# A change to a kernel

A Trainium2 kernel in Tile. Each change is traced through the code before it is run; then its result is given, and at the end why.

## The reference

~~~python
import numpy as np
import jax
import jax.numpy as jnp
def _softmax(x, axis=-1):
    return jax.nn.softmax(x, axis=axis)
def _gelu(x):
    return jax.nn.gelu(x, approximate=True)
def _silu(x):
    return jax.nn.silu(x)
def _sigmoid(x):
    return jax.nn.sigmoid(x)
def _layernorm(x, axis=-1, eps=1e-05):
    m = jnp.mean(x, axis=axis, keepdims=True)
    v = jnp.var(x, axis=axis, keepdims=True)
    return (x - m) / jnp.sqrt(v + eps)
def _scatter_add(tgt, idx, src, axis=0):
    return tgt.at[idx].add(src)
def _segment_sum(src, seg, n):
    return jax.ops.segment_sum(src, seg, n)
kernel_name = 'mk_gnn_resnorm_d2_gnn_r16_177302'
def setup_inputs(seed: int=0):
    np.random.seed(seed)
    _w = jnp.asarray
    def _rec_inputs():
        import jax
        import jax.numpy as jnp
        _gk = jax.random.key(seed)
        x = -0.0001126 + 1 * jax.random.normal(jax.random.fold_in(_gk, 1), (6250, 256), jnp.float32)
        src = jax.random.randint(jax.random.fold_in(_gk, 2), (100000,), 0, 6250, jnp.int32)
        dst = jax.random.randint(jax.random.fold_in(_gk, 3), (100000,), 0, 6250, jnp.int32)
        _o = jnp.argsort(dst, stable=True)
        src = src[_o]
        dst = dst[_o]
        return (x, src, dst)
    x, src, dst = _rec_inputs()
    def _L0_gnn_setup():
        import jax, jax.numpy as jnp
        import numpy as np
        H, C = (4, 64)
        NEG_SLOPE = 0.2
        def _gatv2_layer(x, src, dst, n, Wl, Wr, att, b):
            xl = (x @ Wl).reshape(n, H, C)
            xr = (x @ Wr).reshape(n, H, C)
            e = jax.nn.leaky_relu(xl[src] + xr[dst], NEG_SLOPE)
            logits = jnp.einsum('ehc,hc->eh', e, att)
            m = jax.ops.segment_max(logits, dst, num_segments=n)
            ex = jnp.exp(logits - m[dst])
            denom = jax.ops.segment_sum(ex, dst, num_segments=n)
            alpha = ex / (denom[dst] + 1e-16)
            msg = xl[src] * alpha[:, :, None]
            out = jax.ops.segment_sum(msg, dst, num_segments=n)
            return out.reshape(n, H * C) + b
        key = jax.random.key(seed)
        ks = jax.random.split(key, 10)
        N, E, F = (1875, 30000, 256)
        x = jax.random.normal(ks[0], (N, F), dtype=jnp.float32)
        edge_index = jax.random.randint(ks[1], (2, E), 0, N, dtype=jnp.int64)
        s = 1.0 / np.sqrt(F)
        def w(k, shape):
            return jax.random.uniform(k, shape, jnp.float32, -s, s)
        return {'x': x, 'edge_index': edge_index, 'Wl1': w(ks[2], (F, H * C)), 'Wr1': w(ks[3], (F, H * C)), 'att1': w(ks[4], (H, C)), 'b1': jnp.zeros((H * C,), jnp.float32), 'Wl2': w(ks[5], (F, H * C)), 'Wr2': w(ks[6], (F, H * C)), 'att2': w(ks[7], (H, C)), 'b2': jnp.zeros((H * C,), jnp.float32)}
    _L0_gnn_all = _L0_gnn_setup()
    _L0_gnn_in = {k: v for k, v in _L0_gnn_all.items() if k in ('Wl1', 'Wr1', 'att1', 'b1', 'Wl2', 'Wr2', 'att2', 'b2')}
    del _L0_gnn_all
    def _L1_gnn_setup():
        import jax, jax.numpy as jnp
        import numpy as np
        ALPHA = 0.2
        N_NODES, N_EDGES, N_FEAT, N_HID, N_HEADS = (3125, 50000, 256, 32, 8)
        key = jax.random.key(seed)
        k_h, k_w, k_a, k_s, k_d = jax.random.split(key, 5)
        h = jax.random.normal(k_h, (N_NODES, N_FEAT), dtype=jnp.float32)
        W = jax.random.normal(k_w, (N_HEADS, N_FEAT, N_HID), dtype=jnp.float32) * 0.05
        a = jax.random.normal(k_a, (N_HEADS, 2 * N_HID), dtype=jnp.float32) * 0.05
        src = jax.random.randint(k_s, (N_EDGES,), 0, N_NODES, dtype=jnp.int32)
        dst = jax.random.randint(k_d, (N_EDGES,), 0, N_NODES, dtype=jnp.int32)
        return {'h': h, 'W': W, 'a': a, 'src': src, 'dst': dst}
    _L1_gnn_all = _L1_gnn_setup()
    _L1_gnn_in = {k: v for k, v in _L1_gnn_all.items() if k in ('W', 'a')}
    del _L1_gnn_all
    return {'x': x, 'src': src, 'dst': dst, 'L0_gnn_Wl1': _L0_gnn_in['Wl1'], 'L0_gnn_Wr1': _L0_gnn_in['Wr1'], 'L0_gnn_att1': _L0_gnn_in['att1'], 'L0_gnn_b1': _L0_gnn_in['b1'], 'L0_gnn_Wl2': _L0_gnn_in['Wl2'], 'L0_gnn_Wr2': _L0_gnn_in['Wr2'], 'L0_gnn_att2': _L0_gnn_in['att2'], 'L0_gnn_b2': _L0_gnn_in['b2'], 'L1_gnn_W': _L1_gnn_in['W'], 'L1_gnn_a': _L1_gnn_in['a']}
def reference(x, src, dst, L0_gnn_Wl1, L0_gnn_Wr1, L0_gnn_att1, L0_gnn_b1, L0_gnn_Wl2, L0_gnn_Wr2, L0_gnn_att2, L0_gnn_b2, L1_gnn_W, L1_gnn_a):
    import jax
    import jax.numpy as jnp
    def _L0_gnn_ref(x, edge_index, Wl1, Wr1, att1, b1, Wl2, Wr2, att2, b2):
        import jax, jax.numpy as jnp
        import numpy as np
        H, C = (4, 64)
        NEG_SLOPE = 0.2
        def _gatv2_layer(x, src, dst, n, Wl, Wr, att, b):
            xl = (x @ Wl).reshape(n, H, C)
            xr = (x @ Wr).reshape(n, H, C)
            e = jax.nn.leaky_relu(xl[src] + xr[dst], NEG_SLOPE)
            logits = jnp.einsum('ehc,hc->eh', e, att)
            m = jax.ops.segment_max(logits, dst, num_segments=n)
            ex = jnp.exp(logits - m[dst])
            denom = jax.ops.segment_sum(ex, dst, num_segments=n)
            alpha = ex / (denom[dst] + 1e-16)
            msg = xl[src] * alpha[:, :, None]
            out = jax.ops.segment_sum(msg, dst, num_segments=n)
            return out.reshape(n, H * C) + b
        n = x.shape[0]
        loops = jnp.arange(n, dtype=edge_index.dtype)
        src = jnp.concatenate([edge_index[0], loops])
        dst = jnp.concatenate([edge_index[1], loops])
        h = _gatv2_layer(x, src, dst, n, Wl1, Wr1, att1, b1)
        h = jax.nn.elu(h)
        h = _gatv2_layer(h, src, dst, n, Wl2, Wr2, att2, b2)
        return h
    def _L1_gnn_ref(h, W, a, src, dst):
        import jax, jax.numpy as jnp
        import numpy as np
        ALPHA = 0.2
        N_NODES, N_EDGES, N_FEAT, N_HID, N_HEADS = (3125, 50000, 256, 32, 8)
        N = h.shape[0]
        H, _, D = W.shape
        Wh = jnp.einsum('nf,hfd->hnd', h, W)
        a1, a2 = (a[:, :D], a[:, D:])
        s1 = jnp.einsum('hnd,hd->hn', Wh, a1)
        s2 = jnp.einsum('hnd,hd->hn', Wh, a2)
        e = jax.nn.leaky_relu(s1[:, src] + s2[:, dst], ALPHA)
        seg_max = jax.vmap(lambda x: jax.ops.segment_max(x, dst, num_segments=N))(e)
        ex = jnp.exp(e - seg_max[:, dst])
        denom = jax.vmap(lambda x: jax.ops.segment_sum(x, dst, num_segments=N))(ex)
        attn = ex / denom[:, dst]
        msg = attn[:, :, None] * Wh[:, src]
        out = jax.vmap(lambda m: jax.ops.segment_sum(m, dst, num_segments=N))(msg)
        return jnp.transpose(out, (1, 0, 2)).reshape(N, H * D)
    edge_index = jnp.stack([src, dst])
    x = _layernorm(x + _L0_gnn_ref(x, edge_index, L0_gnn_Wl1, L0_gnn_Wr1, L0_gnn_att1, L0_gnn_b1, L0_gnn_Wl2, L0_gnn_Wr2, L0_gnn_att2, L0_gnn_b2), axis=-1)
    x = _layernorm(x + _L1_gnn_ref(x, L1_gnn_W, L1_gnn_a, src, dst), axis=-1)
    return x
_drawn_inputs = setup_inputs
def setup_inputs(seed=0):
    import zlib
    import numpy as np
    out = dict(_drawn_inputs(seed))
    spreads = {'L0_gnn_b1': (0.0, 0.1), 'L0_gnn_b2': (0.0, 0.1)}
    factors = {'L0_gnn_Wr1': 36.158, 'L0_gnn_att1': 8.0, 'L0_gnn_Wr2': 64.0, 'L0_gnn_att2': 64.0}
    for name, (base, spread) in spreads.items():
        noise = np.random.default_rng([zlib.crc32(name.encode()), seed]).standard_normal(out[name].shape)
        drawn = base * np.exp(spread * noise) if base else spread * noise
        out[name] = jnp.asarray(drawn.astype(out[name].dtype))
    for name, factor in factors.items():
        out[name] = (out[name] * factor).astype(out[name].dtype)
    return out
~~~

## The kernel

This version passes the check below. Parts that the changes do not touch are left out, as marked.

~~~python
import math
from contextlib import ExitStack
import concourse.bass as bass
import concourse.tile as tile
from concourse import mybir
from concourse._compat import with_exitstack
# ... lines 7 to 12 stand in the diff
AX = mybir.AxisListType
PSUM = bass.MemoryType.PSUM
DRAM = bass.MemoryType.DRAM
P = 128
BIG = 1.5e38
SLOPE = 0.2
EPS = 1e-5
FAR = 1 << 20
RUNS = 64
EARLY = (14, 12, 11)
LATE = 4
def columns(E, N, NB):
# ... lines 25 to 35 left out
    for b in range(NB):
        most = P * b
        cols.append(next(
            c for c in range(199) if (over[c] + 3.5 * sd[c] <= most if b else over[c] < 0.01)
        ))
    low = max((c for c in range(199) if N - over[c] <= P // 4), default=0)
    high = next(c for c in range(199) if over[c] <= P // 4)
    pmf += [0.0] * 200
    held = next(
# ... lines 45 to 48 left out
    assert cols[1] <= held < cols[0]
    return cols, low, high, held
@with_exitstack
def tile_general_path(
# ... lines 53 to 60 left out
    b1: bass.AP,
# ... lines 62 to 68 left out
):
    nc = tc.nc
    N, F = x.shape
    E = src.shape[0]
    H2, D2 = att1.shape
    H1, _, D1 = w3.shape
    NB = -(-N // P)
    NP = NB * P
    assert F == 2 * P and N < NP
    T = 8
    KE = -(-E // (P * T)) * T
# ... lines 80 to 84 left out
    consts = ctx.enter_context(tc.tile_pool(name="consts", bufs=1))
    pairs_d = dram.tile([EP, 2], I32, name="pairs_d")
    last_d = dram.tile([NP, 1], I32, name="last_d")
# ... lines 88 to 98 left out
    nc.gpsimd.iota(diff, pattern=[[1, P]], base=0, channel_multiplier=-1,
                   allow_small_or_imprecise_dtypes=True)
# ... lines 101 to 103 left out
    nc.vector.tensor_scalar(above, diff, 0.0, None, op0=OP.is_gt)
    pos1 = consts.tile([P, 1], F32, name="pos1")
    nc.gpsimd.iota(pos1, pattern=[[0, 1]], base=1, channel_multiplier=1,
                   allow_small_or_imprecise_dtypes=True)
# ... lines 108 to 118 left out
    for i, (wl, wr) in enumerate(((wl1, wr1), (wl2, wr2))):
# ... lines 120 to 129 left out
    att = [spread(f"att{i}", a, [[1, F]]) for i, a in enumerate((att1, att2))]
    bias = [spread(f"bias{i}", b, [[1, F]]) for i, b in enumerate((b1, b2))]
    a_src = spread("a_src", a3[:, :D1], [[2 * D1, H1], [1, D1]])
    a_dst = spread("a_dst", a3[:, D1:], [[2 * D1, H1], [1, D1]])
    last_i = consts.tile([P, NB], I32, name="last_i")
    src_s = consts.tile([P, KE], I32, name="src_s")
    dst_s = consts.tile([P, KE], I32, name="dst_s")
# ... lines 137 to 166 left out
    with ExitStack() as es:
        one = es.enter_context(tc.tile_pool(name="sort_one", bufs=1))
        work = es.enter_context(tc.tile_pool(name="sort_work", bufs=2))
        dense = es.enter_context(tc.tile_pool(name="dense0", bufs=2))
        ps = es.enter_context(tc.tile_pool(name="sort_ps", bufs=1, space=PSUM))
# ... lines 172 to 174 left out
        for name, ap, pad in (("src_e", src, 0), ("dst_e", dst, N)):
            t = one.tile([P, KE], I32, name=name)
# ... lines 177 to 187 left out
        pairs = one.tile([P, KE, 2], I32, name="pairs")
# ... lines 189 to 192 left out
        part_i = one.tile([P, KE], I32, name="part_i")
# ... lines 194 to 196 left out
        part_h = one.tile([P, KE], I32, name="part_h")
        nc.vector.tensor_single_scalar(part_h, dst_e, 7, op=OP.logical_shift_right)
# ... lines 199 to 201 left out
        nc.gpsimd.iota(steps, pattern=[[1, P]], base=0, channel_multiplier=0,
                       allow_small_or_imprecise_dtypes=True)
        ones = one.tile([P, P], F32, name="ones")
        nc.vector.memset(ones, 1.0)
        def one_hots(g):
            s = slice(g * T, (g + 1) * T)
            oh_lo = work.tile([P, T, P], BF16, name="oh_lo")
            nc.vector.tensor_tensor(
                oh_lo, steps[:, None, :].to_broadcast([P, T, P]),
                lo[:, s].unsqueeze(2).to_broadcast([P, T, P]), op=OP.is_equal,
            )
            oh_hi = work.tile([P, T, NB], BF16, name="oh_hi")
            nc.vector.tensor_tensor(
                oh_hi, steps[:, None, :NB].to_broadcast([P, T, NB]),
                hi[:, s].unsqueeze(2).to_broadcast([P, T, NB]), op=OP.is_equal,
            )
            return oh_lo, oh_hi
        ph = ps.tile([P, NB], F32, name="ph")
        for g in range(NG):
            oh_lo, oh_hi = one_hots(g)
            for t in range(T):
                nc.tensor.matmul(ph, oh_lo[:, t, :], oh_hi[:, t, :],
                                 start=g == 0 and t == 0, stop=g == NG - 1 and t == T - 1)
        count = one.tile([P, NB], F32, name="count")
        nc.vector.tensor_copy(count, ph)
        pc = ps.tile([P, 2, NB], F32, name="ph")
        nc.tensor.matmul(pc[:, 0, :], ones, count, start=True, stop=True)
        nc.tensor.matmul(pc[:, 1, :], above, count, start=True, stop=True)
# ... lines 230 to 232 left out
        nc.vector.tensor_tensor_scan(upto, ones[:, :NB], block, 0.0, op0=OP.mult, op1=OP.add)
# ... lines 234 to 238 left out
        nc.vector.scalar_tensor_tensor(last, start[:, 0, :], -1.0, count, op0=OP.add, op1=OP.add)
        none = one.tile([P, NB], F32, name="none")
        nc.vector.tensor_scalar(none, count, 0.0, float(FAR), op0=OP.is_equal, op1=OP.mult)
# ... lines 242 to 245 left out
        last_t = one.tile([NB, P], I32, name="last_t")
# ... lines 247 to 249 left out
        for g in range(NG):
            s = slice(g * T, (g + 1) * T)
            oh_lo, oh_hi = one_hots(g)
            pa = ps.tile([P, T, P], BF16, name="pa")
            pn = ps.tile([P, T, NB], F32, name="pn")
            for t in range(T):
                nc.tensor.transpose(pa[:, t, :], oh_lo[:, t, :], identb)
                nc.tensor.matmul(pn[:, t, :], oh_lo[:, t, :], oh_hi[:, t, :], start=True, stop=True)
# ... lines 258 to 260 left out
            for t in range(T):
                to = start[:, t + 1, :] if t + 1 < T else after[:, 0, :]
                nc.vector.tensor_add(to, start[:, t, :], pn[:, t, :])
# ... lines 264 to 268 left out
            nc.vector.tensor_mul(picked, px, oh_hi)
            base = work.tile([P, T], F32, name="base")
            nc.vector.reduce_sum(base, picked, axis=AX.X)
            for t0 in range(0, T, 4):
# ... lines 273 to 276 left out
                for t in range(4):
                    c = g * T + t0 + t
                    equal = work.tile([P, P], F32, name="equal")
                    nc.vector.scalar_tensor_tensor(
                        equal, pk[:, t, :], key[:, c : c + 1], below,
                        op0=OP.is_equal, op1=OP.mult, accum_out=within[:, c : c + 1],
                    )
            place = work.tile([P, T], I32, name="place", bufs=4)
# ... lines 285 to 300 left out
        one = es.enter_context(tc.tile_pool(name="runs", bufs=1))
        ps = es.enter_context(tc.tile_pool(name="runs_ps", bufs=1, space=PSUM))
# ... lines 303 to 332 left out
        nc.vector.tensor_scalar(tail_node, t1, over, float(FAR), op0=OP.mult, op1=OP.add)
# ... lines 334 to 341 left out
        nc.vector.tensor_scalar(tail_to, t2, is_last, float(FAR), op0=OP.mult, op1=OP.add)
    def per_head(t, H, D):
        return t.rearrange("p (h d) -> p h d", h=H)
    def edge_phase(tag, H, D, tab_d, tab_w, other_d, other_w, acc_d, logits):
        W = H * (D + 1)
        S = T + 1
        with ExitStack() as es:
# ... lines 349 to 361 left out
            for g in range(NG):
# ... lines 363 to 399 left out
                for t in range(T):
                    c = g * T + t
                    nc.vector.scalar_tensor_tensor(
                        acc[:, t, :W], prev if t == 0 else acc[:, t - 1, :W], goes[:, c : c + 1],
                        msg[:, t, :], op0=OP.mult, op1=OP.add,
# ... lines 405 to 410 left out
            part = one.tile([P, W + H], F32, name="part")
            nc.vector.tensor_copy(part, acc[:, T - 1, :])
# ... lines 413 to 420 left out
            for h0 in range(0, H, 4):
                pt = ps.tile([P, 4, P], F32, name="pt")
                for h in range(4):
                    nc.tensor.transpose(
                        pt[:, h, :], part[:, W + h0 + h : W + h0 + h + 1].to_broadcast([P, P]), ident
# ... lines 426 to 434 left out
            nc.vector.tensor_sub(scales[:, 0, :], part[:, W:], whole[:, W:])
            nc.vector.tensor_sub(scales[:, 1, :], end[:, W:], whole[:, W:])
            nc.scalar.activation(scales, scales, AF.Exp)
            for i, t in enumerate((part, end)):
# ... lines 439 to 443 left out
            nc.tensor.matmul(pw, same, part[:, :W], start=True, stop=True)
# ... lines 445 to 460 left out
    def leaky(o, i):
        nc.vector.scalar_tensor_tensor(o, i, SLOPE, i, op0=OP.mult, op1=OP.max)
    def logits2(layer):
        def f(work, src_rows, dst_rows, to):
# ... lines 465 to 470 left out
            nc.vector.reduce_sum(to, z4, axis=AX.X)
        return f
    def logits1(work, src_rows, dst_rows, to):
        e = work.tile([P, T, H1], F32, name="e")
        nc.vector.tensor_add(e, src_rows[:, :, W1:], dst_rows)
        leaky(to, e)
    def gatv2_out(layer, work, i):
# ... lines 478 to 499 left out
        nc.vector.tensor_scalar(den, per_head(xl, H2, D2)[:, :, D2], 1e-16, None, op0=OP.add)
# ... lines 501 to 507 left out
    def layer_norm(work, o, t):
# ... lines 509 to 513 left out
        nc.vector.tensor_scalar(sd, mv[:, 1:2], EPS, None, op0=OP.add)
        nc.scalar.activation(sd, sd, AF.Sqrt)
        nc.vector.reciprocal(sd, sd)
        nc.vector.tensor_scalar(o, t, mv[:, 0:1], sd, op0=OP.subtract, op1=OP.mult)
    edge_phase("a", H2, D2, xl_d[0], W2, xr_d[0], F, acc2_d, logits2(0))
    with ExitStack() as es:
        work = es.enter_context(tc.tile_pool(name="node1", bufs=3))
        ps = es.enter_context(tc.tile_pool(name="node1_ps", bufs=2, space=PSUM))
        for i in range(NB):
# ... lines 523 to 527 left out
            nc.vector.scalar_tensor_tensor(h, neg, -1.0, h, op0=OP.add, op1=OP.add)
            tables2(1, work, ps, h, i)
    edge_phase("b", H2, D2, xl_d[1], W2, xr_d[1], F, acc2_d, logits2(1))
    with ExitStack() as es:
        work = es.enter_context(tc.tile_pool(name="node2", bufs=3))
        ps = es.enter_context(tc.tile_pool(name="node2_ps", bufs=2, space=PSUM))
        for i in range(NB):
# ... lines 535 to 544 left out
            for a, to in ((a_src, row[:, W1:]), (a_dst, s2)):
                prod = work.tile([P, F], F32, name="prod")
                nc.vector.tensor_mul(prod, pm[:, :F], a)
                nc.vector.reduce_sum(to, prod.rearrange("p (h d) -> p h d", h=H1), axis=AX.X)
# ... lines 549 to 569 left out
def kernel_body(
# ... lines 571 to 578 left out
    b1: bass.AP,
# ... lines 580 to 586 left out
):
    nc = tc.nc
    N, F = x.shape
    E = src.shape[0]
    NB = -(-N // P)
    NP = NB * P
    cols, low, high, held = columns(E, N, NB)
    CM = max(cols)
# ... lines 595 to 598 left out
    plan = ctx.enter_context(tc.tile_pool(name="plan", bufs=1))
    node_i = plan.tile([P, NB], I32, name="node_i")
    fits = plan.tile([P, 1], I32, name="fits")
    done = plan.tile([P, 1], I32, name="done")
# ... lines 603 to 610 left out
    near_d = dram.tile([NP, CM + F], F32, name="near_d")
    with tc.manual_schedule():
        make_plan(
            tc, x, src, dst, ((wl1, wr1, att1), (wl2, wr2, att2)), (b1, b2), w3, a3,
            cols, low, high, held, node_i, fits, ident, eps, nobody, att, wc, wh, fixed, xl1_d, near_d,
# ... lines 616 to 620 left out
    with tc.If(ok != 0):
        with tc.manual_schedule():
            tile_by_degree(
                tc, x, att1, b1, b2, w3, a3, out, [held] + cols[1:], node_i, near_d, ident, eps, nobody,
# ... lines 625 to 627 left out
    with tc.If(right == 0):
        tile_general_path(
            tc, x, src, dst, wl1, wr1, att1, b1, wl2, wr2, att2, b2, w3, a3, out,
        )
@with_exitstack
def make_plan(
    ctx, tc, x, src, dst, layers, biases, w3, a3, cols, low, high, held, node_i, fits, ident, eps, nobody,
    att, wc, wh, fixed, xl1_d, near_d,
):
    nc = tc.nc
    N, F = x.shape
    E = src.shape[0]
    NB = node_i.shape[1]
    NP = NB * P
    H2, D2 = att[0].shape[1], att[0].shape[2] - 1
# ... lines 643 to 650 stand in the diff
    assert (NP + 1) << SHIFT < 1 << 24 and NB % PART == 0
    by, down = next(
        (m, d) for d in range(24, 8, -1) for m in (-(-(1 << d) // NB),)
        if (NP - 1) * m < 1 << 24 and all(n * m >> d == n // NB for n in range(NP))
    )
    assert NP * by >> down >= P
    SEGS, STEP, BITS = 17, 3, 6
    LEAD = 1 << BITS - 1
    MEAN = E // N
    LONG = MEAN * (STEP - 1) + CM + 2 * LEAD - 1
    WIDE = CM + LEAD - 1
    assert (SEGS - 1) * STEP < NB <= SEGS * STEP
    one = ctx.enter_context(tc.tile_pool(name="plan_one", bufs=1))
# ... lines 664 to 667 left out
    hot = ctx.enter_context(tc.tile_pool(name="plan_hot", bufs=2))
    ps = ctx.enter_context(tc.tile_pool(name="plan_ps", bufs=1, space=PSUM))
    pst = ctx.enter_context(tc.tile_pool(name="table1_ps", bufs=2, space=PSUM))
    dram = ctx.enter_context(tc.tile_pool(name="list_dram", bufs=1, space=DRAM))
    list_d = dram.tile([-(-(LEAD + E) // LONG) * LONG + LONG], I32, name="list_d")
    def iota(name, shape, pattern, base=0, mult=0, dtype=F32):
        t = one.tile(shape, dtype, name=name)
        nc.gpsimd.iota(t, pattern=pattern, base=base, channel_multiplier=mult,
                       allow_small_or_imprecise_dtypes=True)
        return t
    def filled_tile(name, shape, value, dtype=F32):
        t = one.tile(shape, dtype, name=name)
# ... lines 680 to 693 left out
    def left(i, engine):
# ... lines 695 to 703 left out
        for c, prod in enumerate(prods):
# ... lines 705 to 709 left out
    def right(i):
# ... lines 711 to 713 left out
        nc.vector.tensor_scalar(att[i][:, :, :D2], raw3, 1.0 - SLOPE, None, op0=OP.mult)
        nc.vector.memset(wc[i][:, 1, :, :, D2:], 0.0)
        for c in range(2):
            wt3 = wts[1][:, c, :].rearrange("p (h d) -> p h d", h=H2)
            nc.vector.tensor_scalar(wc[i][:, 1, c, :, :D2], wt3, -1.0, None, op0=OP.mult)
# ... lines 719 to 721 left out
    assert P - 32 <= whole < P and NB - odd > PART
    assert whole == P - 1
# ... lines 724 to 726 left out
    group_of = {b: (j, b - b0, b1 - b0) for j, (b0, b1) in enumerate(groups) for b in range(b0, b1)}
    def load_x():
        for b0 in range(0, full_x, PART):
            nc.sync.dma_start(
                x_all[:, b0 : b0 + PART, :],
                bass.AP(tensor=x.tensor, offset=x.offset + b0 * F,
                        ap=[[NB * F, P], [F, PART], [1, F]]),
            )
        for b0 in range(full_x, NB, PART):
            for p0, p1 in ((0, whole // 16 * 16), (whole // 16 * 16, whole)):
                nc.sync.dma_start(
                    x_all[p0:p1, b0 : b0 + PART, :],
                    x[p0 * NB : p1 * NB, :].rearrange("(p b) f -> p b f", b=NB)[:, b0 : b0 + PART, :],
                )
            if b0 < odd:
                nc.sync.dma_start(
                    x_all[whole : whole + 1, b0:odd, :],
                    x[whole * NB + b0 : whole * NB + odd, :].unsqueeze(0),
# ... lines 745 to 748 left out
    def of_nodes(t, b0, b1):
        return t.rearrange("(p b) w -> p b w", b=NB)[:, b0:b1, :]
    kept = [0]
    def keep_x():
        b0, b1 = kept[0] * PART, (kept[0] + 1) * PART
        kept[0] += 1
        nc.sync.dma_start(of_nodes(near_d, b0, b1)[:, :, CM:], x_all[:, b0:b1, :])
# ... lines 756 to 762 left out
    def put_rows(j):
        b0, b1 = groups[j]
        rows = made.pop(j)[:, : b1 - b0, :]
        nc.scalar.copy(rows[:, :, W2], placed[0][:, b0:b1])
        nc.sync.dma_start(of_nodes(xl1_d[:NP], b0, b1), rows)
# ... lines 768 to 781 left out
    def tables(n):
        for i in range(at[0], min(NB, at[0] + n)):
            if i == 0:
                turn(0)
            if i + 1 < NB:
                turn(i + 1)
            table(i)
        at[0] = min(NB, at[0] + n)
    dst_e = one.tile([P, KE], I32, name="dst_e")
    next_e = one.tile([P, 1], I32, name="next_e")
# ... lines 792 to 805 left out
    load(0, "a")
    nc.scalar.preload_act_table_set("natural_log_exp_and_others")
    load_x()
    for _ in range(4):
        keep_x()
    make_identity(nc, ident)
    spot = iota("spot", [P, KE], [[1, KE]], base=1)
# ... lines 813 to 819 stand in the diff
    nc.scalar.dma_start(list_d[LEAD + E :].unsqueeze(0), nothing)
    nc.scalar.dma_start(
        list_d[LEAD : LEAD + E].rearrange("(a b) -> a b", a=a), src.rearrange("(a b) -> a b", a=a)
    )
    far = filled_tile("far", [P, CM], NP, I32)
    ranks = iota("ranks", [P, CM], [[1, CM]])
    usual = iota("usual", [P, SEGS * STEP], [[0, SEGS], [MEAN, STEP]], base=-LEAD)
    ones = filled_tile("ones_f", [P, P], 1.0)
    ones_b = filled_tile("ones_b", [P, P], 1.0, BF16)
    ones_k = filled_tile("ones_k", [P, 512], 1.0)
    steps = iota("steps_k", [P, KEYS, NB], [[1, KEYS], [0, NB]], dtype=BF16)
    nc.gpsimd.memset(eps, EPS)
    nc.gpsimd.memset(nobody, 0.0)
    nc.gpsimd.memset(nobody[:, 0, :W2].rearrange("p (h d) -> p h d", h=H2)[:, :, D2:], -BIG)
# ... lines 834 to 842 stand in the diff
        if b == NB or cols[b] != cols[b0]:
            nc.gpsimd.memset(most[:, b0:b], float(cols[b0]))
            b0 = b
    first = one.tile([P, KE], F32, name="first")
    nc.vector.memset(first[:, :1], 1.0)
    HALF = KE // 2
    HR = RUNS // 2
    edge = one.tile([P, 2, HR + 1], F32, name="edge")
    for h in range(2):
        nc.vector.memset(edge[:, h, :1], float(KE - h * HALF))
    above = one.tile([P, P], F32, name="above_f")
    nc.vector.tensor_scalar(above, diff, 0.0, None, op0=OP.is_gt)
    less = one.tile([P, P], BF16, name="less_b")
    nc.vector.tensor_scalar(less, diff, 0.0, -1.0, op0=OP.is_le, op1=OP.mult)
# ... lines 857 to 861 left out
    nc.vector.scalar_tensor_tensor(
        runs, dst_e, float(1 << SHIFT), spot, op0=OP.mult, op1=OP.add
    )
    nc.vector.tensor_mul(runs, runs, first)
    ends = one.tile([P, RUNS], F32, name="ends")
    for h, part_runs in enumerate((runs[:, HALF:], runs[:, :HALF])):
# ... lines 868 to 871 left out
    tables(8)
# ... lines 873 to 875 left out
    for k, b in enumerate(biases):
# ... lines 877 to 879 left out
    run_i = one.tile([P, RUNS], I32, name="run_i")
    nc.vector.tensor_scalar(run_i, ends, -1.0, None, op0=OP.add)
    part = one.tile([P, 3, RUNS], I32, name="part")
    nc.vector.tensor_single_scalar(part[:, 1, :], run_i, SHIFT, op=OP.logical_shift_right)
    nc.vector.tensor_single_scalar(part[:, 0, :], part[:, 1, :], float(by), op=OP.mult)
    nc.vector.tensor_single_scalar(part[:, 0, :], part[:, 0, :], down, op=OP.logical_shift_right)
    nc.vector.scalar_tensor_tensor(
# ... lines 887 to 910 stand in the diff
                             start=g == 0 and t == 0, stop=g == RUNS // T - 1 and t == T - 1)
        if g + 1 < RUNS // T:
            tables(1)
    count = one.tile([P, NB], F32, name="count")
    nc.vector.tensor_copy(count, ph)
    total = one.tile([P, 1], F32, name="total")
    nc.vector.reduce_sum(total, count, axis=AX.X)
# ... lines 918 to 921 left out
    nc.vector.tensor_tensor_scan(upto, ones_k[:, :NB], count, 0.0, op0=OP.mult, op1=OP.add)
# ... lines 923 to 925 left out
    nc.vector.tensor_sub(flat[:, :NB], upto, count)
    base = one.tile([P, 2], F32, name="base")
    nc.vector.tensor_copy(base, pc)
    begin_f = one.tile([P, SEGS], F32, name="begin_f")
    nc.vector.tensor_scalar(begin_f, within[:, :, 0], base[:, 1:], None, op0=OP.add)
    begin_i = one.tile([P, SEGS], I32, name="begin_i")
    nc.vector.tensor_scalar(begin_i, begin_f, float(E), 0.0, op0=OP.min, op1=OP.max)
    piece_of = one.tile([P, SEGS, LONG], I32, name="piece_of")
# ... lines 934 to 940 left out
    nc.vector.tensor_scalar(key, count, float(high), float(low), op0=OP.min, op1=OP.max)
    nc.vector.tensor_scalar(key, key, -1.0, float(high), op0=OP.mult, op1=OP.add)
    oh = one.tile([P, KEYS, NB], BF16, name="oh")
    nc.vector.tensor_tensor(
        oh, steps, key[:, None, :].to_broadcast([P, KEYS, NB]), op=OP.is_equal
    )
    tables(1)
# ... lines 948 to 951 left out
    for c0, c1 in cuts:
        if c0 == 2 * 512:
            tables(1)
        pk = ps.tile([P, 512], F32, name="pk", bufs=2)
        nc.tensor.matmul(pk[:, : c1 - c0], ones_b, ohf[:, c0:c1], start=True, stop=True)
        nc.vector.tensor_tensor_scan(
            cum[:, c0:c1], ones_k[:, : c1 - c0], pk[:, : c1 - c0],
            cum[:, c0 - 1 : c0] if c0 else 0.0, op0=OP.mult, op1=OP.add,
        )
    tables(1)
    for c0, c1 in cuts:
        if c0 == 2 * 512:
            tables(1)
        pk = ps.tile([P, 512], F32, name="pk", bufs=2)
        nc.tensor.matmul(pk[:, : c1 - c0], less, ohf[:, c0:c1], start=True, stop=True)
        nc.vector.tensor_add(cum[:, c0:c1], cum[:, c0:c1], pk[:, : c1 - c0])
    tables(6)
    nc.vector.tensor_mul(cum, cum, ohf)
    place_f = keep.tile([P, NB], F32, name="place_f")
    nc.vector.reduce_sum(place_f, cum.rearrange("p (k b) -> p b k", k=KEYS), axis=AX.X)
    place = one.tile([P, NB], I32, name="place_i")
    nc.vector.tensor_copy(place, place_f)
# ... lines 974 to 982 stand in the diff
    )
    nc.sync.dma_start(xl1_d[NP:], nobody[:, 0, : W2 + 1])
    placed.append(place_f)
    for j in sorted(made):
        if groups[j][1] <= at[0]:
            put_rows(j)
    wrong = one.tile([P, KE + 2 * NB + 1], F32, name="wrong")
    off = one.tile([P, SEGS, STEP], F32, name="off")
    off_i = one.tile([P, SEGS, STEP], I32, name="off_i")
    bit = one.tile([P, BITS, SEGS, STEP], I32, name="bit")
    def numbers_of_moves():
        nc.vector.tensor_sub(off, within, usual.rearrange("p (s j) -> p s j", s=SEGS))
        nc.vector.tensor_sub(off, off, within[:, :, :1].to_broadcast([P, SEGS, STEP]))
        nc.vector.tensor_scalar(off_i, off, 0.0, float(2 * LEAD - 1), op0=OP.max, op1=OP.min)
        for k in range(BITS):
            nc.vector.tensor_scalar(
                bit[:, k], off_i, k, 1, op0=OP.logical_shift_right, op1=OP.bitwise_and
            )
    def order_of_edges():
        last_of = wrong[:, KE + NB : KE + 2 * NB]
        nc.vector.tensor_tensor(wrong[:, : KE - 1], dst_e[:, : KE - 1], dst_e[:, 1:], op=OP.is_gt)
        nc.vector.tensor_tensor(wrong[:, KE - 1 : KE], dst_e[:, KE - 1 :], next_e, op=OP.is_gt)
        nc.vector.tensor_tensor(
            last_of, off.rearrange("p s j -> p (s j)")[:, :NB],
            off_i.rearrange("p s j -> p (s j)")[:, :NB], op=OP.not_equal,
        )
        nc.vector.tensor_mul(last_of, last_of, count)
# ... lines 1010 to 1041 stand in the diff
    for k in range(STEP):
        for first_at in (0, LEAD):
            data = piece_of[:, :, MEAN * k + first_at : MEAN * k + first_at + WIDE]
            if first_at == 0:
                nc.vector.tensor_copy(moved[:, :, k, :], data)
            else:
                nc.vector.copy_predicated(
                    moved[:, :, k, :],
                    bit[:, BITS - 1, :, k : k + 1].to_broadcast([P, SEGS, WIDE]), data,
                )
    tables(17)
    every = moved.rearrange("p s j w -> p (s j) w")
    bits = bit.rearrange("p b s j -> p b (s j)")
    for k in range(BITS - 2, -1, -1):
        n = CM + (1 << k) - 1
        nc.vector.copy_predicated(
# ... lines 1058 to 1073 stand in the diff
    near = every[:, :NB, :CM]
    no = one.tile([P, NB, CM], I32, name="no")
    spans = [(k, min(NB, k + 9)) for k in range(0, NB, 9)]
    def lacking(k0, k1):
        shape = [P, k1 - k0, CM]
        nc.vector.tensor_tensor(
            no[:, k0:k1, :], ranks[:, None, :].to_broadcast(shape),
            count[:, k0:k1].unsqueeze(2).to_broadcast(shape), op=OP.is_ge,
        )
    def fill(k0, k1):
        shape = [P, k1 - k0, CM]
# ... lines 1085 to 1087 left out
        nc.gpsimd.dma_start(
            near_d.rearrange("(p k) c -> p k c", k=NB)[:, k0:k1, :CM].bitcast(I32),
# ... lines 1090 to 1095 left out
    nc.vector.tensor_scalar(many, pb[:, 1:], float(P), None, op0=OP.is_gt)
    nc.vector.tensor_add(many, many, pb[:, :1])
    nc.vector.tensor_scalar(fits, many, 0.0, None, op0=OP.is_equal)
    tables(NB)
# ... lines 1100 to 1102 left out
def tile_by_degree(
    ctx, tc, x, att1, b1, b2, w3, a3, out, cols, node_i, near_d, ident, eps, nobody,
    xl1_d, att, wc, wh, fixed, done,
):
    nc = tc.nc
    N, F = x.shape
    H2, D2 = att1.shape
    H1, _, D1 = w3.shape
    NB = -(-N // P)
    NP = NB * P
    T = 9
    A1 = F + H1
    W2 = H2 * (D2 + 1)
    CM = near_d.shape[1] - F
    FEW = CM - cols[0]
    dram = ctx.enter_context(tc.tile_pool(name="deg_dram", bufs=1, space=DRAM))
    consts = ctx.enter_context(tc.tile_pool(name="deg_consts", bufs=1))
# ... lines 1120 to 1124 left out
    near = consts.tile([P, NB, CM + F], F32, name="near_r")
    sources = near[:, :, :CM].bitcast(I32)
    x1 = near[:, :, CM:]
# ... lines 1128 to 1130 left out
    assert (NP + 1) << KEY < 1 << 24
    CK = -(-max(cols) // 8) * 8
    numbers = consts.tile([P, P], F32, name="numbers")
    nc.gpsimd.iota(numbers, pattern=[[1, P]], base=0, channel_multiplier=0,
                   allow_small_or_imprecise_dtypes=True)
    number = numbers[:, :CK]
    mine = consts.tile([P, 1], F32, name="own_number")
    nc.gpsimd.iota(mine, pattern=[[0, 1]], base=0, channel_multiplier=1,
                   allow_small_or_imprecise_dtypes=True)
    node_of = consts.tile([P, P], F32, name="node_of")
    edges_of = consts.tile([P, P], F32, name="edges_of")
    hot = consts.tile([P, FEW], F32, name="few_hot")
    lack = consts.tile([P, FEW], F32, name="few_lack")
    few_at = consts.tile([P, 2], I32, name="few_at")
    few_row = consts.tile([P, max(W2 + 1, A1)], F32, name="few_row")
    soon = consts.tile([P, len(EARLY), max(EARLY)], I32, name="soon")
# ... lines 1147 to 1160 left out
    for k, h in enumerate((a3[:, :D1], a3[:, D1:])):
# ... lines 1162 to 1167 left out
    def last_weights():
        prod = consts.tile([P, F], F32, name="wh_prod")
        for c in range(2):
            for j, a in enumerate((a_src, a_dst)):
# ... lines 1172 to 1176 left out
    def node(b):
        return bass.IndirectOffsetOnAxis(ap=node_i[:, b : b + 1], axis=0)
# ... lines 1179 to 1187 left out
    def find_few(work, ps):
        got = work.tile([P, 1 + FEW], F32, name="few_got", bufs=1)
        nc.vector.tensor_copy(got[:, 1:], sources[:, 0, cols[0] :])
        nc.vector.tensor_single_scalar(lack, got[:, 1:], float(NP), op=OP.is_lt)
        n = work.tile([P, 2], F32, name="few_n", bufs=1)
        nc.vector.reduce_sum(n[:, :1], lack, axis=AX.X)
        nc.vector.tensor_scalar(lack, lack, -1.0, BIG, op0=OP.add, op1=OP.mult)
        nc.vector.tensor_scalar(edges_of, numbers, mine, None, op0=OP.is_gt)
        po = ps.tile([P, 1], F32, name="few_o", tag="tp")
        nc.tensor.matmul(po, edges_of, n[:, :1], start=True, stop=True)
        nc.vector.tensor_copy(got[:, :1], po)
        nc.vector.tensor_add(n[:, 1:], n[:, :1], got[:, :1])
        nc.vector.tensor_scalar(node_of, numbers, got[:, :1], None, op0=OP.is_ge)
        nc.vector.scalar_tensor_tensor(
            node_of, numbers, n[:, 1:], node_of, op0=OP.is_lt, op1=OP.mult
        )
        pk = ps.tile([P, 1 + FEW], F32, name="few_k", tag="tp")
        nc.tensor.matmul(pk, node_of, got, start=True, stop=True)
        which = work.tile([P, 1], F32, name="few_which", bufs=1)
        nc.vector.tensor_sub(which, mine, pk[:, :1])
        nc.vector.tensor_scalar(hot, numbers[:, :FEW], which, None, op0=OP.is_equal)
        at_k = work.tile([P, FEW], F32, name="few_at_k", bufs=1)
        nc.vector.tensor_mul(at_k, hot, pk[:, 1:])
# ... lines 1211 to 1220 left out
    def few_logits(work, ps, lg, few, H):
        each = work.tile([P, FEW, H], F32, name="few_each", bufs=1)
        nc.vector.tensor_mul(
            each, few.unsqueeze(1).to_broadcast([P, FEW, H]),
            hot.unsqueeze(2).to_broadcast([P, FEW, H]),
        )
        pf = ps.tile([P, FEW, H], F32, name="few_lg", tag="tp")
        nc.tensor.matmul(
            pf.rearrange("p k h -> p (k h)"), edges_of, each.rearrange("p k h -> p (k h)"),
            start=True, stop=True,
        )
        nc.vector.tensor_add(
            lg[:, cols[0] : cols[0] + FEW, :] if lg.shape[1] == CM else lg[:, cols[0] + 1 :, :],
            pf, lack.unsqueeze(2).to_broadcast([P, FEW, H]),
        )
    def few_sum(work, ps, wt, S, H, width):
# ... lines 1237 to 1243 left out
        each = work.tile([P, FEW, H], F32, name="few_weight", bufs=1)
        nc.vector.tensor_mul(each, pw, hot.unsqueeze(2).to_broadcast([P, FEW, H]))
        weight = work.tile([P, H], F32, name="few_wt", bufs=1)
        nc.vector.reduce_sum(weight, each.rearrange("p k h -> p h k"), axis=AX.X)
        part = work.tile([P, F], F32, name="few_part", bufs=1)
        nc.vector.tensor_mul(
            per_head(part, H), per_head(few_row[:, : H * width], H)[:, :, : F // H],
            weight.unsqueeze(2).to_broadcast([P, H, F // H]),
        )
        return part
# ... lines 1254 to 1256 left out
    def begin(own, table, width):
        for b, n in enumerate(EARLY):
            begun[b] = row_tiles(b, own)
            gather_rows(b, *begun[b], own, table[:AHEAD], soon, width, 0, n)
    def sort_sources(work, ps, b):
        n = cols[b]
        keys = work.tile([P, CK], F32, name="keys")
        nc.vector.memset(keys, -float(NP << KEY))
        nc.vector.tensor_single_scalar(
            keys[:, :n], spots[:, b, :n], -float(1 << KEY), op=OP.mult
# ... lines 1267 to 1273 left out
        places = work.tile([P, CK], I32, name="places")
        nc.vector.tensor_single_scalar(places, order, -1.0, op=OP.mult)
        nc.vector.tensor_single_scalar(spots[:, b, :n], places[:, :n], KEY, op=OP.logical_shift_right)
        e = EARLY[b]
        nc.vector.tensor_single_scalar(soon[:, b, :e], spots[:, b, :e], AHEAD - 1, op=OP.min)
        nc.vector.tensor_single_scalar(
            late[:, b : b + 1], spots[:, b, e - 1 : e], float(AHEAD), op=OP.is_ge
        )
        if b + 1 == len(EARLY):
            pb = ps.tile([P, b + 1], F32, name="pb", tag="tp")
            nc.tensor.matmul(pb, ones, late, start=True, stop=True)
            bad = work.tile([P, 1], F32, name="bad")
            nc.vector.reduce_sum(bad, pb, axis=AX.X)
            nc.vector.tensor_single_scalar(done, bad, 0.0, op=OP.is_equal)
# ... lines 1288 to 1303 left out
    def weights(work, ps, lg, S, H, wt=None, scalar=0, last=None):
# ... lines 1305 to 1333 left out
    def weighted_sum(work, ps, rows, cut, wts, H, width, between, plus, more=False):
# ... lines 1335 to 1337 left out
        for k, t in enumerate(plus):
# ... lines 1339 to 1357 left out
    def added_up(work, prod, rows, cut, wts, H, width, between):
        wt, _ = wts
        acc = work.tile([P, F], F32, name="acc_v", bufs=2)
        base = 0
        for k, (g, (s0, s1)) in enumerate(zip(rows, cut)):
# ... lines 1363 to 1370 left out
            if k + 1 == len(cut) or cut[k + 1][1] - base > prod.shape[1]:
                part = acc if base == 0 else work.tile([P, F], F32, name="part_v", bufs=1)
# ... lines 1373 to 1377 left out
                base = s1
# ... lines 1379 to 1535 left out
    def finish1(work, pst, b, acc):
# ... lines 1537 to 1542 left out
        def rest():
# ... lines 1544 to 1552 left out
            def tables(hT):
                made = []
                for j in range(2):
                    made.append(pst.tile([P, W2], F32, name="pm", tag="tp"))
                    product(made[j], hT, wc[1][:, j])
                return lambda: [put(j, to, made[j]) for j, to in enumerate((xl2_d, xr2_d))]
# ... lines 1559 to 1571 left out
    def finish2(work, pst, b, h):
        mv, sd = spread_of(work, h)
        def rest():
            layer_norm(x1[:, b, :], h, mv, sd)
            def tables(hT):
                pm = pst.tile([P, F + 2 * H1], F32, name="pm3", tag="tp")
                product(pm, hT, wh)
                def put():
                    row = work.tile([P, A1], F32, name="row3")
                    nc.scalar.copy(row, pm[:, :A1])
                    nc.scalar.copy(s2[:, b, :], pm[:, A1:])
                    nc.sync.dma_start(wh_d[b * P : (b + 1) * P], row)
                return put
# ... lines 1585 to 1597 left out
        ps = es.enter_context(tc.tile_pool(name="ps3", bufs=3, space=PSUM))
# ... lines 1599 to 1695 left out
~~~

## The check

Each version is built for the chip and then run in the instruction-level simulator with its race detector on. The run must end, and the outputs must be finite and agree with the reference within bounds. A version can fail by a data race, a semaphore race, a deadlock, NaN or inf, wrong values, a read of memory that it has not written, or a refusal by the build. The simulator fills memory that was never written with NaN and refuses most reads of bytes that still belong to an earlier tile. Tile gives a tile its slot at its first write; tiles of one tag take their slots in the order in which the code first writes them, while other ready work may be reordered; a deadlock over slots is found when the kernel is built. The race detector takes semaphore waits and drains, with what follows from them, as order. Queue order serves between TensorE's matmuls and transposes, except in the row-tile case below; on another engine it does not order a compute instruction's write after an earlier compute instruction's read, whatever the distance. It also counts as data races, when nothing orders them, two engines on one PSUM bank and 32-partition quadrant, reads included; two matmuls from different row tiles of one tiling mode into one bank and quadrant; and two Pool instructions in which different Q7 cores both read or both write the same 16 partitions, the cores being counted from each operand's start partition. A wait on an engine's compute instruction covers its earlier compute instructions. Most reads of SBUF or PSUM bytes last written under another tensor's name are refused, padding included.

## Change 1, to the kernel above

~~~diff
--- before.py
+++ after.py
@@ -7,6 +7,7 @@
 from concourse.masks import make_identity
 F32 = mybir.dt.float32
 BF16 = mybir.dt.bfloat16
+F16 = mybir.dt.float16
 I32 = mybir.dt.int32
 AF = mybir.ActivationFunctionType
 OP = mybir.AluOpType
@@ -643,8 +644,16 @@
     H1, _, D1 = w3.shape
     W2 = H2 * (D2 + 1)
     CM = max(cols)
-    T = 16
+    T, TP = 16, 18
     KE = -(-E // (P * T)) * T
+    VAL = CM + 2
+    val_by, val_down = next(
+        (m, d) for d in range(6, 20) for m in (-(-(1 << d) // VAL),)
+        if all(n * m >> d == n // VAL for n in range(NB * VAL))
+    )
+    assert NB * VAL <= 1 << 11 and NB * VAL * val_by < 1 << 24
+    cut_p = [(0, TP)] + [(b, min(NB, b + T)) for b in range(TP, NB, T)]
+    NBP = TP + -(-(NB - TP) // T) * T
     PART = 7
     SHIFT = KE.bit_length()
     KEYS = high - low + 1
@@ -813,7 +822,7 @@
     diff = iota("diff_f", [P, P], [[1, P]], mult=-1)
     nothing = filled_tile("nothing", [1, list_d.shape[0] - E - LEAD], 0, I32)
     nc.gpsimd.memset(next_e, NP)
-    each = iota("each", [P, P, T], [[1, P], [0, T]], dtype=BF16)
+    each = iota("each", [P, P, TP], [[1, P], [0, TP]], dtype=F16)
     left(0, nc.gpsimd)
     a = next(d for d in range(512, 0, -16) if E % d == 0)
     nc.scalar.dma_start(list_d[:LEAD].unsqueeze(0), nothing[:, :LEAD])
@@ -834,9 +843,11 @@
     nc.gpsimd.memset(nobody[:, 0, W2 : W2 + 1], float(NP))
     nc.gpsimd.memset(nobody[:, 1, F : F + H1], -BIG)
     part_of = iota("part_of", [P, 1], [[0, 1]], mult=1)
-    vals = one.tile([P, 2, NB], BF16, name="vals")
-    nc.gpsimd.iota(vals[:, 0, :], pattern=[[1, NB]], base=0, channel_multiplier=0,
-                   allow_small_or_imprecise_dtypes=True)
+    blocks_of = iota("blocks_of", [P, NB], [[VAL, NB]])
+    vals = one.tile([P, NBP], F16, name="vals")
+    to = one.tile([P, 2, NBP], F16, name="to")
+    nc.gpsimd.memset(vals, 0.0)
+    nc.gpsimd.memset(to, 255.0)
     most = one.tile([P, NB], F32, name="most")
     b0 = 0
     for b in range(1, NB + 1):
@@ -887,24 +898,24 @@
         part[:, 1, :], part[:, 0, :], -float(NB), part[:, 1, :], op0=OP.mult, op1=OP.add
     )
     nc.vector.tensor_single_scalar(part[:, 2, :], run_i, (1 << SHIFT) - 1, op=OP.bitwise_and)
-    lohi = one.tile([P, 2, RUNS], BF16, name="lohi")
-    nc.vector.tensor_copy(lohi, part[:, :2, :])
+    lohi = one.tile([P, 2, RUNS], F16, name="lohi")
+    nc.vector.tensor_scalar(lohi, part[:, :2, :], 255.0, -1.0, op0=OP.min, op1=OP.max)
     nc.vector.tensor_copy(edge[:, :, 1:], part[:, 2, :].rearrange("p (h r) -> p h r", h=2))
-    size = one.tile([P, RUNS], BF16, name="size")
+    size = one.tile([P, RUNS], F16, name="size")
     nc.vector.tensor_sub(
         size.rearrange("p (h r) -> p h r", h=2), edge[:, :, :HR], edge[:, :, 1:]
     )
     ph = ps.tile([P, NB], F32, name="ph", tag="ph")
     for g in range(RUNS // T):
         s = slice(g * T, (g + 1) * T)
-        oh_hi = hot.tile([P, NB, T], BF16, name="oh_hi")
+        oh_hi = hot.tile([P, NB, TP], F16, name="oh_hi")[:, :, :T]
         nc.vector.tensor_tensor(
-            oh_hi, each[:, :NB, :], lohi[:, 1:2, s].to_broadcast([P, NB, T]), op=OP.is_equal
+            oh_hi, each[:, :NB, :T], lohi[:, 1:2, s].to_broadcast([P, NB, T]), op=OP.is_equal
         )
         nc.vector.tensor_mul(oh_hi, oh_hi, size[:, None, s].to_broadcast([P, NB, T]))
-        oh_lo = hot.tile([P, P, T], BF16, name="oh_lo")
+        oh_lo = hot.tile([P, P, TP], F16, name="oh_lo")[:, :, :T]
         nc.vector.tensor_tensor(
-            oh_lo, each, lohi[:, 0:1, s].to_broadcast([P, P, T]), op=OP.is_equal
+            oh_lo, each[:, :, :T], lohi[:, 0:1, s].to_broadcast([P, P, T]), op=OP.is_equal
         )
         for t in range(T):
             nc.tensor.matmul(ph, oh_lo[:, :, t], oh_hi[:, :, t],
@@ -974,9 +985,10 @@
     piece = one.tile([P, 2, NB], I32, name="piece")
     nc.vector.tensor_single_scalar(piece[:, 0, :], place, P - 1, op=OP.bitwise_and)
     nc.vector.tensor_single_scalar(piece[:, 1, :], place, 7, op=OP.logical_shift_right)
-    nc.vector.tensor_scalar(vals[:, 1, :], count, 255.0, None, op0=OP.min)
-    to = one.tile([P, 2, NB], BF16, name="to")
-    nc.vector.tensor_copy(to, piece)
+    nc.vector.scalar_tensor_tensor(
+        vals[:, :NB], count, float(VAL - 1), blocks_of, op0=OP.min, op1=OP.add
+    )
+    nc.vector.tensor_copy(to[:, :, :NB], piece)
     nc.sync.dma_start(
         next_e[:last],
         bass.AP(tensor=dst.tensor, offset=dst.offset + KE, ap=[[KE, last], [1, 1]]),
@@ -1010,32 +1022,29 @@
         nc.vector.tensor_scalar(
             wrong[:, KE + 2 * NB :], base[:, :1], float(E), None, op0=OP.not_equal
         )
-    pp = ps.tile([P, 3, NB], F32, name="pp")
-    for b0 in range(0, NB, T):
-        n = min(T, NB - b0)
+    pp = ps.tile([P, 2, NB], F32, name="pp")
+    for g, (b0, b1) in enumerate(cut_p):
+        n = TP if g == 0 else T
         s = slice(b0, b0 + n)
-        oh_hi = hot.tile([P, NB, T], BF16, name="oh_hi")[:, :, :n]
+        oh_hi = hot.tile([P, NB, TP], F16, name="oh_hi")[:, :, :n]
         nc.vector.tensor_tensor(
             oh_hi, each[:, :NB, :n], to[:, 1:2, s].to_broadcast([P, NB, n]), op=OP.is_equal
         )
-        given = hot.tile([P, 3, NB, T], BF16, name="given")[:, :, :, :n]
+        given = hot.tile([P, 2, NB, TP], F16, name="given")[:, :, :, :n]
         nc.vector.tensor_scalar(given[:, 0], oh_hi, part_of, None, op0=OP.mult)
-        for j in range(2):
-            nc.vector.tensor_mul(
-                given[:, 1 + j], oh_hi, vals[:, j : j + 1, s].to_broadcast([P, NB, n])
-            )
-        oh_lo = hot.tile([P, P, T], BF16, name="oh_lo")[:, :, :n]
+        nc.vector.tensor_mul(given[:, 1], oh_hi, vals[:, None, s].to_broadcast([P, NB, n]))
+        oh_lo = hot.tile([P, P, TP], F16, name="oh_lo")[:, :, :n]
         nc.vector.tensor_tensor(
             oh_lo, each[:, :, :n], to[:, 0:1, s].to_broadcast([P, P, n]), op=OP.is_equal
         )
-        for t in range(n):
-            b = b0 + t
+        for b in range(b0, b1):
+            t = b - b0
             nc.tensor.matmul(pp, oh_lo[:, :, t], given[:, :, :, t], start=b == 0, stop=b == NB - 1)
-        if b0 + n < NB:
-            tables(2)
-        if b0 == T:
+        if b1 < NB:
+            tables(3)
+        if g == 0:
             numbers_of_moves()
-        if b0 == 2 * T:
+        if g == 1:
             order_of_edges()
             left(1, nc.gpsimd)
     moved = one.tile([P, SEGS, STEP, WIDE], I32, name="moved")
@@ -1058,16 +1067,26 @@
             every[:, :, :n], bits[:, k, :].unsqueeze(2).to_broadcast([P, SEGS * STEP, n]),
             every[:, :, 1 << k : (1 << k) + n],
         )
-    got = one.tile([P, 3, NB], F32, name="got")
+    got = one.tile([P, 2, NB], F32, name="got")
     nc.vector.tensor_copy(got, pp)
+    got_i = one.tile([P, 2, NB], I32, name="got_i")
+    nc.vector.tensor_copy(got_i[:, 0, :], got[:, 1, :])
+    nc.vector.tensor_single_scalar(got_i[:, 1, :], got_i[:, 0, :], float(val_by), op=OP.mult)
+    nc.vector.tensor_single_scalar(
+        got_i[:, 1, :], got_i[:, 1, :], val_down, op=OP.logical_shift_right
+    )
     nc.vector.scalar_tensor_tensor(
-        node_i, got[:, 0, :], float(NB), got[:, 1, :], op0=OP.mult, op1=OP.add
+        node_i, got[:, 0, :], float(NB), got_i[:, 1, :], op0=OP.mult, op1=OP.add
     )
-    nc.vector.tensor_tensor(wrong[:, KE : KE + NB], got[:, 2, :], most, op=OP.is_gt)
+    counts = one.tile([P, NB], F32, name="counts")
+    nc.vector.scalar_tensor_tensor(
+        counts, got_i[:, 1, :], -float(VAL), got[:, 1, :], op0=OP.mult, op1=OP.add
+    )
+    nc.vector.tensor_tensor(wrong[:, KE : KE + NB], counts, most, op=OP.is_gt)
     bad = one.tile([P, 2], F32, name="bad")
     nc.vector.reduce_sum(bad[:, :1], wrong, axis=AX.X)
     nc.vector.tensor_scalar(
-        bad[:, 1:], got[:, 2, :1], -float(held), 0.0, op0=OP.add, op1=OP.max
+        bad[:, 1:], counts[:, :1], -float(held), 0.0, op0=OP.add, op1=OP.max
     )
     pb = ps.tile([P, 2], F32, name="pb", tag="ph")
     nc.tensor.matmul(pb, ones, bad, start=True, stop=True)
~~~

### Trace

1. The diff, hunk by hunk:
 - Adds `F16`.
 - `T, TP = 16, 18`; adds `VAL`, `val_by`, `val_down`, `cut_p`, `NBP` and an assert.
 - `each` becomes F16 `[P, P, 18]`.
 - `vals` becomes F16 `[P, NBP]`; `to` moves up as `[P, 2, NBP]`; both get Pool memsets; `blocks_of` is new.
 - `lohi` and `size` become F16, `lohi` clamped; the histogram one-hots become slices of 18-wide tiles.
 - `vals` packs block and count; `to` is filled only up to `NB`.
 - The permutation loop runs three groups into a two-row `pp`; the `tables` calls and the two helpers move.
 - The tail decodes `got` through `got_i` and `counts`.

2. Constants. N = 6250 gives NB = 49 and NP = 6272; E = 100000 gives KE = 784. CM is `max(cols)`, and `cols[0]` is the first c with `over[c] < 0.01`. The lines that form `over` are left out. If it is the expected number of nodes above degree c at mean 16, the tail beyond 37 gives about 0.0128 and beyond 38 about 0.005, so CM = 38 and VAL = 40. Then NB * VAL = 1960, within `1 << 11`. One degree more gives 41 * 49 = 2009, also within.

3. Does the reciprocal search end? With VAL = 40, d = 16 gives m = 1639 and an excess of 1639 * 40 - 65536 = 24. The worst n = 1959 gives 1959 * 24 = 47016, below 65536, so the quotient is exact. At d = 15 the excess 32 gives 62688, above 32768, so that candidate is refused and the search goes on. 1960 * 1639 = 3212440 is under 2^24. Both asserts hold.

4. Group bounds. `cut_p` is (0,18), (18,34), (34,49), and NBP = 18 + 32 = 50. First trip: n = 18, s = 0:18. Middle: n = 16, s = 18:34. Last: n = 16, s = 34:50, inside 50 columns. Who writes column 49 before that read? `nc.gpsimd.memset(vals, 0.0)` and `nc.gpsimd.memset(to, 255.0)` write it under the same names; the later Vector writes cover `:NB` only. Tile orders memset, partial write and read by tile history. The matmuls run b = 34 to 48, t = 0 to 14, so column t = 15 is made and never multiplied. The padding is finite and unused.

5. Histogram operands. `hot.tile([P, NB, TP], ...)[:, :, :T]` is a 16-wide view of 18-wide rows. The writer `oh_hi` covers NB by 16, and `oh_hi[:, :, t]` steps by 18 elements at t below 16. Are the two pad columns read? No access names them here. In group 0 of the second loop all 18 are written before use. `oh_lo` behaves alike, and all matmul operands are F16 on both sides.

6. F16 overflow. An empty run has `run_i` = -1, whose logical shift leaves 4194303, beyond F16's range, so an unclamped copy would give inf. `nc.vector.tensor_scalar(lohi, part[:, :2, :], 255.0, -1.0, op0=OP.min, op1=OP.max)` bounds it to -1..255. Could clamping create a false match? `each` holds 0..127, and values inside that range are unchanged, while clamped ones land on -1 or 255. For -1, `part[:, 0]` is 4194303 * 2675, beyond int32; saturated and shifted by 17 it is 16383, so lo becomes 255; a pattern of the sign bit alone would give 16384. Padding node NP is covered by `assert NP * by >> down >= P`. `size` lies between about -1023 and 1023 and is exact in F16. Counts stay exact.

7. Packing. `vals[:, :NB]` is min(count, 39) + 40 * b, at most 1920 + 39 = 1959. F16 holds integers to 2048 exactly. `blocks_of` is F32 from Pool's iota, written before. `given[:, 0]` holds partition numbers up to 127. Each slot of `pp` gets one node, since `place` numbers the nodes; the remaining products are zero, and PSUM sums in FP32. Clipping at 39 rather than 255: `most` never exceeds CM = 38, so an oversize count is still above it. A clipped excess in `bad[:, 1:]` occurs only where `wrong` already refuses the plan.

8. Decode. Node with partition 5, block 48, count 16: `got[:, 1]` = 1936; `got_i[:, 0]` = 1936; times 1639 = 3173104; shifted by 16 = 48. `node_i` = 5 * 49 + 48; `counts` = 1936 - 1920 = 16. The Trainium skill's Vector page says integers are computed in FP32, exact below 2^24, which covers the product; the shift works on raw bits of an I32 tile. Reading `got_i` I32 beside `got` F32 has a counterpart in `runs`, formed from `dst_e` I32 and `spot` F32, and inputs convert to FP32. No accessor of a third row of `got` is printed.

9. PSUM. `pp` is 2 * 49 * 4 = 392 bytes, one bank. `start=b == 0` happens once and `stop=b == NB - 1` once, at b = 48. Does a `tables` matmul between groups clear its bits? The PSUM page says a first matmul clears its own bank and quadrants, and live PSUM tiles have separate banks, so the sum survives.

10. Interleaving. Formerly b0 = 0, 16, 32 each called `tables(2)`: six. Now b1 = 18 and 34 each call `tables(3)`: six. `left(1, nc.gpsimd)` still follows all six. `numbers_of_moves` comes one group earlier and needs `within` and `usual`, both earlier. `order_of_edges` follows it and reads `off`, written there. `hot` has two buffers: the third `given` waits for group 0's matmuls, already issued on TensorE. No cycle appears.

11. Space and engines. Growth: `each` 512, `oh_lo` 1024, `oh_hi` 392; `given` falls by 2 * 1176 = 2352. New small tiles and changes add about 500. Net is about 70 bytes before padding; the total cannot be formed. Pool touches SBUF only.

12. Weighing. The riskiest new access is the read of column 49 in the last group, closed by the two memsets; the next is F16 exactness, closed by 1959 below 2048 and the clamp. What remains is the unprinted formation of `cols` and unseen uses of the changed names. The forecast is a pass.

Verdict before the run: it passes the check (chance of passing: 87 in 100).

### Result

The version passed the check. It also gave the right result on a Trainium2 chip.

## Why change 1 passed

A near version produced NaN or inf:

~~~text
NonfiniteError: lohi_343 has 588 nonfinite elements, 0.5859375%
~~~

From that version to this one:

~~~diff
--- before.py
+++ after.py
@@ -900,5 +900,5 @@
     nc.vector.tensor_single_scalar(part[:, 2, :], run_i, (1 << SHIFT) - 1, op=OP.bitwise_and)
     lohi = one.tile([P, 2, RUNS], F16, name="lohi")
-    nc.vector.tensor_copy(lohi, part[:, :2, :])
+    nc.vector.tensor_scalar(lohi, part[:, :2, :], 255.0, -1.0, op0=OP.min, op1=OP.max)
     nc.vector.tensor_copy(edge[:, :, 1:], part[:, 2, :].rearrange("p (h r) -> p h r", h=2))
     size = one.tile([P, RUNS], F16, name="size")
~~~

The riskiest place is the narrowing of `lohi` from BF16 to F16. An empty run has `run_i` = -1. Its logical shift by 10 gives 4194303, and times 2675 that exceeds int32. If that product saturates, row 0 becomes 16383 and row 1 becomes 4194303 - 49 * 16383 = 3391536. F16 holds 16383 after rounding as a finite number, but 3391536 turns to inf. The line `nc.vector.tensor_scalar(lohi, part[:, :2, :], 255.0, -1.0, op0=OP.min, op1=OP.max)` bounds both rows first. `each` counts 0 to 127, so 255 and -1 match nothing, and block numbers up to 48 and parts up to 127 pass unchanged.

The near version had `nc.vector.tensor_copy(lohi, part[:, :2, :])` there. Its message fits row 1: 588 / 0.5859375% is 100352 = 128 * 49 * 16, the broadcast read `lohi[:, 1:2, s]`, and 588 = 12 * 49, so likely twelve inf values, each read 49 times. The rule, that a nonfinite value read as F16 by a Vector instruction on the way, as here from `lohi`, is refused, comes from the message; the overflow is arithmetic on the code. The kernel before the change was protected by BF16, whose range holds such values. The packed value, at most 1959 if CM is 38, is also exact in F16.

The trace in hindsight. The deciding step is 6, which found the empty run, the F16 overflow and the clamp that closes it. One inference in it skips a step, though its conclusion is true: "leaves 4194303, beyond F16's range, so an unclamped copy would give inf". Row 1 is rewritten with `-float(NB)` before the copy, so by the saturated product that step assumes the copied value is 3391536; inf follows all the same. The other numbers recount: 1639 and 16, 47016, 62688, 50 columns, 392 bytes, six table calls, about 70 bytes of growth. CM = 38 in step 2 rests on left-out lines and was named as such. The pass settles the doubts about space and the unseen uses for these inputs.

To carry over. When a tile goes from BF16 to F16, trace the sentinel and empty entries through the integer steps to the value actually stored, and look for a clamp to a finite value that matches nothing downstream.
